# A change to a kernel

A Trainium2 kernel in raw Bass. Each change is traced through the code before it is run; then its result is given, and at the end why.

## The kernel

This version passes the check below. Parts that the changes do not touch are left out, as marked.

~~~python
from contextlib import ExitStack
import numpy as np
import concourse.bass as bass
from concourse import mybir
F32 = mybir.dt.float32
F32R = mybir.dt.float32r
BF16 = mybir.dt.bfloat16
I32 = mybir.dt.int32
U32 = mybir.dt.uint32
U16 = mybir.dt.uint16
ALU = mybir.AluOpType
ACT = mybir.ActivationFunctionType
AX = mybir.AxisListType
P = 128
LEAD = 18
BIG = 4096.0
# ... lines 17 to 22 left out
def done(n):
    return n + (1 + LEAD)
def freed(n, depth):
    return n + (1 + LEAD - depth)
def build_layer(nc, x, src, dst, Wq, bq, Wv, bv, Wg, bg, gamma, beta, out):
    N, D = x.shape
    E = src.shape[0]
    B = D // P
    TILES = -(-N // P)
    FULL = N // P
    TAIL = N - FULL * P
    CHUNKS = -(-E // P)
    GROUPS = -(-CHUNKS // P)
    HIST = -(-CHUNKS // TILES)
    PER_TILE = 18
# ... lines 38 to 41 left out
    COLS = GROUPS * P
    LN_EPS = 1e-5
    NORM_EPS = 1e-10
    QV_STEPS, COS_STEPS, SIN_STEPS, OUT_STEPS = 3, 4, 6, 4
# ... lines 46 to 57 left out
    with ctx:
# ... lines 59 to 64 left out
        nodes = sb("nodes", [P, TILES * D], F32)
        weights = sb("weights", [P, 4, B, D], F32R)
        split = sb("split", [P, 8, D], F32R)
        rows = sb("rows", [P, 4, D], F32R)
        operands = sb("operands", [P, 8, D], F32R)
        stage = sb("stage", [P, 6, D], F32)
        own_rows = sb("own_rows", [P, D], F32)
        combine = sb("combine", [P, D], F32)
        bias = sb("bias", [P, 2, D], F32)
# ... lines 74 to 77 left out
        src_cols = sb("src_cols", [P, COLS], U16)
        dst_cols = sb("dst_cols", [P, COLS], F32)
        index_slots = sb("index_slots", [P, PER_TILE], U32)
        one_hot = sb("one_hot", [P, SPLIT, P], F32R)
        ident = sb("ident", [P, P], F32)
        ident_r = sb("ident_r", [P, P], F32R)
        node_id = sb("node_id", [P, P], F32)
        dst_slots = sb("dst_slots", [P, 2 * PER_TILE], F32)
# ... lines 86 to 88 left out
        row_sum = sb("row_sum", [P, TILES], F32)
        schedule = sb("schedule", [1, 3 * TILES], I32)
        stats = sb("stats", [P, 6, 8], F32)
        moment_sums = sb("moment_sums", [P, 8], F32)
        sums = sb("sums", [P, B, 4], F32R)
        cs = sb("cs", [P, TILES, 4], F32R)
        both_parts = sb("both_parts", [4, 2], F32)
        bn_parts = sb("bn_parts", [P, 3, 6], F32)
        small = sb("small", [P, 16], F32)
        first_node = sb("first_node", [P, TILES], F32)
# ... lines 99 to 127 stand in the diff
                   .bitcast(BF16).rearrange("p (c j) -> p c j", j=P) for h in range(2)]
        DIVW = TILES + 1
        div_base = 2 * HALF[0] * 64
        div_hot = [stage[:, 2:6, :].rearrange("p a d -> p (a d)")
                   [:, div_base + h * HALF[0] * DIVW // 2:div_base + (h + 1) * HALF[0] * DIVW // 2]
                   .bitcast(BF16).rearrange("p (c j) -> p c j", j=DIVW) for h in range(2)]
        iota_bf = sb("iota_bf", [P, P], BF16)
        zero_bf = sb("zero_bf", [P, P], BF16)
        raws = [nodes[:, (32 + n * B) * D:(32 + (n + 1) * B) * D].rearrange("p (k n) -> p k n", n=D)
                for n in range(3)]
        g_hi, g_lo = split[:, 0:4, :], split[:, 4:8, :]
        hi_ring = [split[:, n, :] for n in range(SPLIT)]
        row_ring = [split[:, SPLIT + n, :] if n < 5 else rows[:, n - 5, :] for n in range(RING)]
        def plain(ap):
            return ap.bitcast(F32)
        def tile_of(ap, t, w=D):
            return ap[:, t * w:(t + 1) * w] if isinstance(t, int) else ap[:, bass.ds(t * w, w)]
        def dram_rows(ap, t, r):
            return ap[t * P:t * P + r, :] if isinstance(t, int) else ap[bass.ds(t * P, r), :]
        def column(ap, c):
            return ap[:, c:c + 1] if isinstance(c, int) else ap[:, bass.ds(c, 1)]
        s = {}
        for name in (
# ... lines 151 to 157 stand in the diff
            "q_kept", "angle_ready", "cos_sin_ready", "m_summed", "m_hi", "moment_ready",
            "moment_hi", "sums_kept", "sums_turned", "cs_rounded", "o_products", "o_hi", "o_norm_ready", "o_stats1", "o_squared1", "o_squared2",
            "o_final", "o_scaled2", "dve_chain", "edges_f", "ident_ready", "raw_split",
            "edges_turned", "edges_kept", "limits_ready", "limits_turned", "ranges_ready",
            "ranges_turned", "schedule_ready", "dst_staged", "bins_used", "bins_ready", "g_x_split",
            "degrees_summed", "dinv_ready", "chunk_hot", "chunk_split",
            "extra_split", "gcn_summed", "v_summed", "spread_step", "extremes_turned",
            "factor_spread", "cs_split", "o_split", "o_normed", "o_root1", "o_stats2",
            "o_root2", "variance_linked", "factors_linked", "norm_linked", "mix_linked",
            "affine_linked", "o_factors_linked", "g_raw_loaded", "q_raw_loaded", "v_raw_loaded",
# ... lines 168 to 170 left out
        g_x_loaded = [sem(f"g_x_loaded{n}") for n in range(2)]
        x_loaded = [sem(f"x_loaded{n}") for n in range(3)]
# ... lines 173 to 179 left out
        def wait_apart(eng, semaphore, value):
            value = eng.to_reg(value) if not isinstance(value, int) else value
            eng.wait_ge(s["setup_done"], 1)
# ... lines 183 to 192 left out
        def after_last(n):
            return isinstance(n, int) and n > FULL
        def in_flight(k, i, steps, span):
            for back in (1, 0):
                for j in range(steps):
                    at = k - span * j + PER_TILE * back
                    if exists(i - back) and at >= 0 and not after_last((i - back) * steps + j):
                        yield (i - back) * steps + j, j, at
        @block.sync
        def _(sp):
            sp.wait_ge(s["pads_set"], 1)
            for ap, nat, arrived in ((dst, dst_nat, s["dst_loaded"]), (src, src_nat, s["src_loaded"])):
                view = nat.rearrange("p (g e) -> p g e", e=P)
                whole = (GROUPS - 1) * P
                left = E // P - whole
                sp.dma_start(view[:, 0:GROUPS - 1, :],
                             ap[0:whole * P].rearrange("(g p e) -> p g e", p=P, e=P)).then_inc(arrived, 16)
                sp.dma_start(view[0:left, GROUPS - 1, :],
# ... lines 211 to 225 stand in the diff
                sp.wait_ge(s["g_x_split"], done(t))
# ... lines 227 to 237 stand in the diff
                sp.dma_start(both, xt_view(t)).then_inc(x_loaded[j], 16)
            sp.wait_ge(s["g_summed"], done(FULL))
            for n in range(4):
                sp.wait_ge(xt_stored[n], 16 * len(range(n, TILES, 4)))
            for j in range(QV_STEPS):
                x_load(j, j)
            for t in range(0, TILES):
                sp.wait_ge(s["g_scaled"], t + 1)
                sp.dma_start(dram_rows(table, t, P), tile_of(nodes, t)).then_inc(s["table_written"], 16)
            sp.wait_ge(s["table_written"], 16 * TILES)
            def own_load(seq):
                sp.wait_ge(s["own_added"], freed(seq, 1))
                sp.dma_start(own_rows[:, :], dram_rows(table, seq, P)).then_inc(s["own_loaded"], 16)
            def combine_load(seq):
                sp.wait_ge(s["combined_stored"], seq * 16)
                sp.dma_start(combine[:, :], dram_rows(values, seq, P)).then_inc(s["combine_loaded"], 16)
# ... lines 254 to 271 left out
            def v_load(g, slot, t):
                sp.wait_ge(s["m_split"], freed(g, 2))
                sp.dma_start(stage[:, slot, :], dram_rows(values, t, P)).then_inc(mv_loaded[slot], 16)
# ... lines 275 to 282 left out
            sp.wait_ge(s["v_kept"], done(TILES - 1))
            sp.wait_ge(s["q_biased"], done(TILES - 1))
            sp.dma_start(bias[:, 1, :], row(bg)).then_inc(s["rows_bias_loaded"], 16)
            sp.dma_start(bias[:, 0, :], row(gamma)).then_inc(s["rows_bias_loaded"], 16)
# ... lines 287 to 290 left out
            sp.wait_ge(s["moment_split"], 8)
            sp.dma_start(bias[:, 1, :], row(beta)).then_inc(s["rows_bias_loaded"], 16)
            def out_loads(i, j, r):
# ... lines 294 to 296 left out
                sp.dma_start(stage[:, 2 + j, :], dram_rows(combined, n, P)).then_inc(oc_loaded[j], 16)
                sp.wait_ge(s["o_stats2"], freed(n, 2))
                sp.dma_start(stage[0:r, j % 2, :], dram_rows(x, n, r)).then_inc(ox_loaded[j % 2], 16)
# ... lines 300 to 307 left out
            out_loads(OUT_LOOPS, 0, TAIL)
            sp.wait_ge(o_stored[0], 16 * (OUT_LOOPS + 1))
            for j in range(1, OUT_STEPS):
                sp.wait_ge(o_stored[j], 16 * OUT_LOOPS)
        @block.gpsimd
# ... lines 313 to 318 stand in the diff
                               pattern=[[-1, P]], channel_multiplier=1).then_inc(s["consts_set"], 1)
            pool.iota(node_id[:, :], pattern=[[1, P]], base=0, channel_multiplier=0,
                      allow_small_or_imprecise_dtypes=True)
            pool.iota(iota_bf[:, :], pattern=[[1, P]], base=0, channel_multiplier=0,
                      allow_small_or_imprecise_dtypes=True)
            pool.iota(chunk_id, pattern=[[P, GROUPS]], base=0, channel_multiplier=1,
                      allow_small_or_imprecise_dtypes=True)
            pool.iota(first_node[:, :], pattern=[[P, TILES]], base=0, channel_multiplier=0,
                      allow_small_or_imprecise_dtypes=True)
            pool.memset(zero_bf[:, :], 0.0).then_inc(s["consts_set"], 1)
            pool.sem_inc(s["chunk_indexed"], LEAD)
            pool.sem_inc(s["extra_indexed"], LEAD)
            pool.wait_ge(s["setup_done"], 1)
# ... lines 332 to 334 left out
            def gather_tile(seq):
                first = pool.value_load(column(schedule, seq), min_val=0, max_val=CHUNKS - 1)
                surplus = surplus_of(pool, seq)
                at = seq % 2 * PER_TILE
                if seq >= 2:
                    pool.wait_ge(s["chunk_hot"], done(chunk_number(seq - 2, PER_TILE - 1)))
                pool.tensor_copy(dst_slots[:, at:at + PER_TILE], dst_cols[:, bass.ds(first, PER_TILE)])\
                    .then_inc(s["dst_staged"], 1)
                for k in range(PER_TILE):
                    if k % BATCH == 0:
                        wait_apart(pool, s["chunk_rounded"], freed(chunk_number(seq, k + BATCH - 1), PER_TILE))
                        pool.tensor_copy(index_slots[:, k:k + BATCH], src_cols[:, bass.ds(first + k, BATCH)])\
                            .then_inc(s["chunk_indexed"], 1)
                        pool.wait_ge(s["chunk_indexed"], done(seq * (PER_TILE // BATCH) + k // BATCH))
                    wait_apart(pool, s["chunk_summed"], freed(chunk_number(seq, k), RING))
# ... lines 350 to 353 left out
                with pool.If(surplus > 0):
                    first, end = surplus_range(pool, seq)
                    with pool.Fori(first + PER_TILE, end) as c:
                        had = pool.snap(extras_done)
                        wait_apart(pool, s["extra_summed"], had + LEAD)
                        pool.tensor_copy(extra_index[:, :], column(src_cols, c))\
                            .then_inc(s["extra_indexed"], 1)
                        wait_apart(pool, s["extra_indexed"], had + (1 + LEAD))
                        pool.indirect_dma_start(
                            out=plain(extra_row[:, :]), out_offset=None, in_=table,
# ... lines 364 to 369 left out
        def _(act):
            for name in ("g_x_hi", "g_kept", "chunk_rounded", "q_rect", "q_root",
                         "q_kept", "m_hi", "o_hi", "o_root1", "o_root2", "o_scaled2"):
# ... lines 373 to 382 stand in the diff
                act.wait_ge(s["g_x_turned"], done(t))
                act.wait_ge(s["g_summed"], freed(t, 4))
                act.wait_ge(xt_stored[t % 4], t // 4 * 16)
                act.copy(x_hi, turned).then_inc(s["g_x_hi"], 1)
# ... lines 387 to 400 stand in the diff
                n = chunk_number(seq, k)
                act.wait_ge(landed[k % RING], seq * (16 * PER_TILE // RING) + 16 * (k // RING + 1))
                act.wait_ge(s["chunk_summed"], freed(n, SPLIT))
                act.copy(hi_ring[k % SPLIT], plain(row_ring[k % RING])).then_inc(s["chunk_rounded"], 1)
            def extra_chunks(seq, surplus):
                with act.If(surplus > 0):
                    first, end = surplus_range(act, seq)
                    with act.Fori(first + PER_TILE, end):
# ... lines 409 to 411 left out
                        act.copy(extra_hi[:, :], plain(extra_row[:, :])).then_inc(s["extra_rounded"], 1)
                        act.reg_add(extras_done, extras_done, 1)
            def store_combined(seq):
                if exists(seq):
                    act.wait_ge(s["gcn_combined"], done(seq))
                    act.dma_start(dram_rows(combined, seq, P), combine[:, :]).then_inc(s["combined_stored"], 16)
            def v_store(t, j):
                act.wait_ge(s["v_kept"], done(t))
                act.dma_start(dram_rows(values, t, P), stage[:, 3 + j, :]).then_inc(v_stored[j], 16)
            def q_rectify(t):
                q = tile_of(nodes, t)
                act.wait_ge(s["q_biased"], done(t))
                act.activation(q, q, ACT.Relu).then_inc(s["q_rect"], 1)
            def q_root(t, j):
                act.wait_ge(s["q_stats"], done(t))
                act.activation(stats[:, j, 2:3], stats[:, j, 1:2], ACT.Sqrt, bias=ln_eps).then_inc(s["q_root"], 1)
            def q_normalise(t, j):
                q = tile_of(nodes, t)
                act.wait_ge(s["q_scaled"], done(t))
                act.activation(q, q, ACT.Relu, scale=stats[:, j, 3:4], bias=stats[:, j, 4:5],
                               accum_out=column(row_sum, t)).then_inc(s["q_kept"], 1)
# ... lines 433 to 455 left out
            def m_round(sweep, g, slot, before, t):
                f_hi, v_hi = operands[:, 4 * slot, :], operands[:, 4 * slot + 2, :]
                act.wait_ge(s["m_summed"], freed(g, 2))
# ... lines 459 to 462 left out
            def moments_hi(sweep):
                for b in range(B):
                    act.wait_ge(s["moment_ready"], 4 * sweep + b + 1)
                    act.copy(weights[:, 2 * sweep, b, :], stage[:, 2 + b, :]).then_inc(s["moment_hi"], 1)
# ... lines 467 to 486 left out
            def o_round(n, slot):
                act.wait_ge(s["o_turned"], done(n))
                act.wait_ge(s["o_products"], freed(n, 2))
                act.copy(operands[:, 2 * slot, :], turned_banks[slot][:, :]).then_inc(s["o_hi"], 1)
# ... lines 491 to 498 left out
            def o_last(n, j, r):
# ... lines 500 to 504 left out
                act.dma_start(dram_rows(out, n, r), z).then_inc(o_stored[j], 16)
# ... lines 506 to 530 left out
        def _(dve):
            def linked(name, item, count):
                step = [0]
                def link(ins, apart=False):
                    step[0] += 1
                    ins.then_inc(s[name], 1)
                    if apart:
                        wait_apart(dve, s[name], item * count + step[0])
                    else:
                        dve.wait_ge(s[name], item * count + step[0])
                return link
            link = linked("dve_chain", 0, 0)
            for name in ("g_x_split", "bins_ready", "chunk_split", "own_added", "gcn_combined",
                         "v_kept", "q_biased", "q_stats", "q_scaled", "m_split", "o_split", "o_norm_ready",
# ... lines 545 to 548 left out
            dve.wait_ge(s["consts_set"], 3)
            dve.wait_ge(s["dst_loaded"], 48)
            dve.wait_ge(s["src_loaded"], 48)
            dve.tensor_copy(dst_f, dst_nat).then_inc(s["edges_f"], 1)
# ... lines 553 to 608 stand in the diff
                cols = lambda ap: (ap[:, c0:c0 + count] if isinstance(t, int) else ap[:, bass.ds(c0, count)])
                dve.wait_ge(s["bins_used"], freed(t * 2 + half, 2))
# ... lines 611 to 634 stand in the diff
            dve.wait_ge(s["root_taken"], 1)
            dve.reciprocal(dinv[:, :], dinv[:, :]).then_inc(s["dinv_ready"], 1)
            dve.wait_ge(s["dinv_ready"], 1)
            dve.wait_ge(s["g_kept"], done(FULL))
            for i in range(0, FULL // 4):
                for n in range(4):
                    g = tile_of(nodes, i * 4 + n)
                    dve.tensor_scalar(g, g, column(dinv, i * 4 + n), None, ALU.mult).then_inc(s["g_scaled"], 1)
            g = tile_of(nodes, FULL)
            dve.tensor_scalar(g, g, dinv[:, FULL:FULL + 1], None, ALU.mult).then_inc(s["g_scaled"], 1)
            def chunk(seq, k):
# ... lines 646 to 648 left out
                dve.wait_ge(s["chunk_summed"], freed(n, SPLIT))
                dve.tensor_scalar(one_hot[:, k % SPLIT, :], node_id[:, :], float(seq * P),
                                  column(dst_slots, seq % 2 * PER_TILE + k), ALU.add, ALU.is_equal)\
# ... lines 652 to 655 left out
            def add_own(seq):
                dve.wait_ge(s["combine_loaded"], seq * 16 + 16)
                dve.wait_ge(s["own_loaded"], seq * 16 + 16)
                dve.scalar_tensor_tensor(combine[:, :], own_rows[:, :], column(dinv, seq), combine[:, :],
                                         ALU.mult, ALU.add).then_inc(s["own_added"], 1)
# ... lines 661 to 672 left out
            def combine_tile(seq):
                if exists(seq):
                    dve.wait_ge(s["own_added"], done(seq))
                    dve.wait_ge(s["gcn_summed"], done(seq))
                    dve.scalar_tensor_tensor(combine[:, :], gcn_banks[seq % 2][:, :], column(dinv, seq), combine[:, :],
                                             ALU.mult, ALU.add).then_inc(s["gcn_combined"], 1)
# ... lines 679 to 684 left out
            def v_keep(stores, t, j):
                dve.wait_ge(v_stored[j], stores * 16)
                dve.wait_ge(s["v_summed"], done(t))
                dve.tensor_tensor(stage[:, 3 + j, :], banks[2 + j][:, :], bias[:, 1, :], ALU.add)\
                    .then_inc(s["v_kept"], 1)
            def q_bias(t, j):
                dve.wait_ge(s["q_summed"], done(t))
                dve.tensor_tensor(tile_of(nodes, t), banks[5 + j][:, :], bias[:, 0, :], ALU.add)\
                    .then_inc(s["q_biased"], 1)
# ... lines 694 to 874 left out
        def _(pe):
            for name in ("g_x_turned", "g_summed", "bins_used", "chunk_summed", "gcn_summed",
                         "v_summed", "q_summed", "m_summed", "o_turned", "o_normed", "o_products"):
# ... lines 878 to 881 left out
            def products(out_ap, pairs, start, stop):
                for n, ((a_hi, a_lo), (b_hi, b_lo)) in enumerate(pairs):
                    pe.matmul(out_ap, a_hi, b_hi, start=start and n == 0, stop=False, skip_group_check=True)
                    pe.matmul(out_ap, a_hi, b_lo, start=False, stop=False, skip_group_check=True)
                    last = pe.matmul(out_ap, a_lo, b_hi, start=False, stop=stop and n == len(pairs) - 1,
                                     skip_group_check=True)
# ... lines 888 to 911 stand in the diff
                return last
            def g_turn(t, i, n, r):
                pe.wait_ge(g_x_loaded[n], i * 16 + 16)
                pe.wait_ge(s["g_x_split"], freed(t, 2))
                turn(banks[1 + n], stage[:, n, :], r).then_inc(s["g_x_turned"], 1)
            def bins(t, half):
                pe.wait_ge(s["bins_ready"], done(t * 2 + half))
                for c in range(HALF[half]):
# ... lines 920 to 945 stand in the diff
                slot = k % SPLIT
                if k == 0:
                    pe.wait_ge(s["gcn_combined"], freed(seq, 2))
# ... lines 949 to 953 left out
            def end_tile(seq, surplus):
                with pe.If(surplus > 0):
                    first, end = surplus_range(pe, seq)
                    with pe.Fori(first + PER_TILE, end):
# ... lines 958 to 964 left out
                pe.matmul(gcn_banks[seq % 2][:, 0:8], ident_r[:, :], zeros_r[:, 0:8], start=False, stop=True,
                          skip_group_check=True).then_inc(s["gcn_summed"], 1)
            def x_product(bank_, j, blocks, which):
# ... lines 968 to 995 stand in the diff
            pe.wait_ge(s["spread_step"], 1)
            pe.matmul(banks[3][0:1, 0:P], small[:, 0:1], ident[:, :], start=True, stop=True)
            pe.matmul(banks[3][0:1, P:2 * P], small[:, 1:2], ident[:, :], start=True, stop=True)\
                .then_inc(s["extremes_turned"], 1)
            pe.wait_ge(s["spread_step"], 2)
            pe.matmul(banks[2][:, 0:1], ones[:, :], small[0:1, 6:7], start=True, stop=True)\
                .then_inc(s["factor_spread"], 1)
            def m_products(sweep, slot, t, r, blocks):
                f = operands[0:r, 4 * slot, :], operands[0:r, 4 * slot + 1, :]
                v = operands[0:r, 4 * slot + 2, :], operands[0:r, 4 * slot + 3, :]
                for b in blocks:
# ... lines 1007 to 1013 left out
                    last = products(banks[3 + b][:, :], [(f_b, v)], False, False)
                return last
            def m_rounds(sweep, loops, steps, seq0, span):
# ... lines 1017 to 1020 left out
                for i in range(0, loops):
                    for k in range(PER_TILE):
                        for j in range(steps):
                            at = k - span * j
                            if at == 0:
                                pe.wait_ge(s["m_split"], done(i * steps + (j + sweep * TILES)))
                            if 0 <= at < span:
                                blocks = [at] if span == 4 else ([0, 1], [2], [3])[at]
                                last = m_products(sweep, (j + sweep) % 2, i * steps + j, P, blocks)
                                if at == span - 1:
                                    last.then_inc(s["m_summed"], 1)
# ... lines 1032 to 1035 left out
                pe.wait_ge(s["m_split"], done(FULL + sweep * TILES))
                m_products(sweep, sweep, FULL, TAIL, range(B)).then_inc(s["m_summed"], 1)
            pe.wait_ge(s["v_kept"], done(FULL))
            pe.wait_ge(s["q_biased"], done(FULL))
# ... lines 1040 to 1044 left out
            for b in range(B):
                last = pe.matmul(banks[2][:, 2 * b:2 * b + 2], sum_rows[:, b * P:(b + 1) * P], both_parts[:, :],
                                 start=True, stop=True)
            last.then_inc(s["sums_turned"], 1)
            pe.wait_ge(s["moment_ready"], 4)
            m_rounds(1, SIN_LOOPS, SIN_STEPS, SIN_SEQ, 3)
            def o_turn(n, slot):
                pe.wait_ge(s["o_split"], freed(n, 2))
                pe.wait_ge(s["o_norm_ready"], freed(n, 2))
                turn(turned_banks[slot], tile_of(nodes, n), P).then_inc(s["o_turned"], 1)
            def o_pairs(slot, blocks):
                hi, lo = operands[:, 2 * slot, :], operands[:, 2 * slot + 1, :]
                return [(hi[:, b * P:(b + 1) * P], lo[:, b * P:(b + 1) * P]) for b in blocks]
            def o_norms(n, slot):
                pe.wait_ge(s["o_split"], done(n))
                both = turned_banks[slot]
                for b, (hi, lo) in enumerate(o_pairs(slot, range(B))):
                    pe.matmul(both[:, 0:4], hi, sums[:, b, :], start=b == 0, stop=False, skip_group_check=True)
                    last = pe.matmul(both[:, 0:2], lo, sums[:, b, 0:2], start=False, stop=b == B - 1,
                                     skip_group_check=True)
                last.then_inc(s["o_normed"], 1)
            def o_product(which, slot, blocks):
                pairs = [(f, (weights[:, 2 * which, b, :], weights[:, 2 * which + 1, b, :]))
# ... lines 1068 to 1112 left out
~~~

## The check

Each version is built for the chip and then run in the instruction-level simulator with its race detector on. The run must end, and the outputs must be finite and agree with the reference within bounds. A version can fail by a data race, a semaphore race, a deadlock, NaN or inf, wrong values, a read of memory that it has not written, or a refusal by the build. The simulator fills memory that was never written with NaN and refuses most reads of bytes that still belong to an earlier tile.

## Change 1, to the kernel above

~~~diff
--- before.py
+++ after.py
@@ -99,29 +99,30 @@
         ones = sb("ones", [1, P], F32)
         banks = [bank(f"bank{n}") for n in range(8)]
         gcn_banks = banks[0:2]
+        edge_banks = banks[6], banks[7], banks[0], banks[4]
         sum_rows = stage[0:4, 2, :]
         turned_banks = banks[2], banks[7]
         ln_eps = small[:, 15:16]
-        scratch = nodes[:, 0:16 * COLS]
         part = lambda n, w=COLS: nodes[:, n * COLS:n * COLS + w]
         dst_nat = part(0).bitcast(I32)
         src_nat = part(1).bitcast(I32)
-        dst_f = part(2)
-        src_f = part(3)
-        dst_i = part(4).bitcast(I32)
-        mod_i = part(5).bitcast(I32)
-        div_i = part(6).bitcast(I32)
-        neg = part(7)
-        bias_raw = part(8, D)
-        bins = stage[:, 2, :]
-        chunk_id = nodes[:, 9 * COLS:9 * COLS + GROUPS]
-        limit = nodes[:, 10 * COLS:10 * COLS + TILES]
-        grid = nodes[:, 11 * COLS:11 * COLS + TILES * GROUPS].rearrange("p (t g) -> p t g", g=GROUPS)
-        ext = nodes[:, 12 * COLS:12 * COLS + 2 * GROUPS]
-        lim_lo = nodes[:, 13 * COLS:13 * COLS + TILES]
-        lim_hi = nodes[:, 13 * COLS + 64:13 * COLS + 64 + TILES]
-        col = nodes[:, 14 * COLS:14 * COLS + 8]
-        dst_mod = combine[:, :].bitcast(BF16)[:, 0:COLS]
+        src_f = part(2)
+        dst_i = part(3).bitcast(I32)
+        mod_i = part(4).bitcast(I32)
+        div_i = part(5).bitcast(I32)
+        late = 25 * D
+        dst_f = nodes[:, late:late + COLS]
+        neg = nodes[:, late + COLS:late + 2 * COLS]
+        misc = nodes[:, late + 2 * COLS:late + 3 * COLS]
+        bias_raw = nodes[:, late + 3 * COLS:late + 3 * COLS + D]
+        chunk_id = misc[:, 0:GROUPS]
+        limit = misc[:, 8:8 + TILES]
+        ext = misc[:, 64:64 + 2 * GROUPS]
+        col = misc[:, 80:88]
+        lim_lo = misc[:, 96:96 + TILES]
+        lim_hi = misc[:, 160:160 + TILES]
+        grid = misc[:, 256:256 + TILES * GROUPS].rearrange("p (t g) -> p t g", g=GROUPS)
+        dst_mod = nodes[:, 47 * D:47 * D + COLS]
         dst_div = own_rows[:, :].bitcast(BF16)[:, 0:COLS]
         HALF = (-(-HIST // 2), HIST // 2)
         mod_hot = [stage[:, 2:6, :].rearrange("p a d -> p (a d)")[:, h * HALF[0] * 64:(h + 1) * HALF[0] * 64]
@@ -151,7 +152,7 @@
             "setup_done", "pads_set", "dst_loaded", "src_loaded", "bias_loaded", "g_x_turned",
             "g_scaled", "table_written", "own_added", "own_loaded", "combined_stored",
             "combine_loaded", "m_split", "v_kept", "q_biased", "rows_bias_loaded",
-            "moment_split", "o_turned", "consts_set", "chunk_indexed", "extra_indexed",
+            "moment_split", "o_turned", "consts_set", "columns_ready", "chunk_indexed", "extra_indexed",
             "chunk_rounded", "chunk_summed", "extra_landed", "extra_summed", "raw_rounded",
             "g_summed", "g_x_hi", "g_kept", "degrees_kept", "root_taken", "extra_rounded",
             "gcn_combined", "q_summed", "q_rect", "q_stats", "q_root", "q_scaled",
@@ -211,15 +212,20 @@
                              ap[whole * P:(whole + left) * P].rearrange("(p e) -> p e", e=P)).then_inc(arrived, 16)
                 sp.dma_start(view[left:left + 1, GROUPS - 1, 0:E - E // P * P],
                              ap[E // P * P:E].rearrange("(p e) -> p e", p=1)).then_inc(arrived, 16)
-            for raw, weight, arrived in zip(raws, (Wg, Wq, Wv), ("g_raw_loaded", "q_raw_loaded", "v_raw_loaded")):
+            def g_load(n, t, r):
+                sp.wait_ge(s["g_x_turned"], freed(t, 2))
+                sp.dma_start(stage[0:r, n, :], dram_rows(x, t, r)).then_inc(g_x_loaded[n], 16)
+            def raw_load(raw, weight, arrived):
                 sp.dma_start(raw, weight.rearrange("(k p) n -> p k n", p=P)).then_inc(s[arrived], 16)
+            raw_load(raws[0], Wg, "g_raw_loaded")
+            g_load(0, 0, P)
+            g_load(1, 1, P)
+            raw_load(raws[1], Wq, "q_raw_loaded")
+            raw_load(raws[2], Wv, "v_raw_loaded")
             row = lambda v: v.rearrange("(a n) -> a n", a=1).to_broadcast([P, D])
             sp.dma_start(bias[:, 0, :], row(bq)).then_inc(s["bias_loaded"], 16)
             sp.dma_start(bias[:, 1, :], row(bv)).then_inc(s["bias_loaded"], 16)
             sp.dma_start(bias_raw, row(bg)).then_inc(s["bias_loaded"], 16)
-            def g_load(n, t, r):
-                sp.wait_ge(s["g_x_turned"], freed(t, 2))
-                sp.dma_start(stage[0:r, n, :], dram_rows(x, t, r)).then_inc(g_x_loaded[n], 16)
             def xt_view(t):
                 return dram_rows(turned_x, t, P).rearrange("p (l d) -> p l d", d=D)
             def xt_store(t):
@@ -227,11 +233,9 @@
                 both = plain(operands[:, :, :]).rearrange("p (l n) d -> p l n d", l=2)[:, :, t % 4, :]
                 sp.dma_start(xt_view(t), both).then_inc(xt_stored[t % 4], 16)
             for t in range(0, TILES):
-                g_load(t % 2, t, TAIL if t == FULL else P)
-                if t >= 2:
-                    xt_store(t - 2)
-            xt_store(FULL - 1)
-            xt_store(FULL)
+                if t + 2 < TILES:
+                    g_load(t % 2, t + 2, TAIL if t + 2 == FULL else P)
+                xt_store(t)
             def x_load(t, j):
                 sp.wait_ge(s["q_summed"], freed(t, QV_STEPS))
                 both = plain(operands[:, 0:6, :]).rearrange("p (l n) d -> p l n d", l=2)[:, :, j, :]
@@ -313,6 +317,7 @@
         def _(pool):
             pool.memset(dst_nat, -1)
             pool.memset(src_nat, 0).then_inc(s["pads_set"], 1)
+            pool.memset(nodes[:, 47 * D + COLS:], 0.0)
             pool.memset(ident[:, :], 0.0).then_inc(s["consts_set"], 1)
             pool.wait_ge(s["consts_set"], 1)
             pool.affine_select(out=ident[:, :], in_=ident[:, :], compare_op=ALU.not_equal, fill=1.0, base=0,
@@ -373,10 +378,10 @@
                 act.sem_inc(s[name], LEAD)
             extras_done = act.alloc_register("act_extras")
             act.reg_mov(extras_done, 0)
-            for n, (name, hi) in enumerate((("g_raw_loaded", g_hi), ("q_raw_loaded", weights[:, 0, :, :]),
-                                            ("v_raw_loaded", weights[:, 2, :, :]))):
+            def round_weight(n, name, hi):
                 act.wait_ge(s[name], 16)
                 act.copy(hi, raws[n]).then_inc(s["raw_rounded"], 1)
+            round_weight(0, "g_raw_loaded", g_hi)
             def g_step(t, n, r):
                 turned = banks[1 + n][:, :].rearrange("p (b c) -> p b c", c=P)[:, :, 0:r]
                 x_hi = operands[:, t % 4, :].rearrange("p (b c) -> p b c", c=P)[:, :, 0:r]
@@ -387,14 +392,24 @@
             def g_keep(t, n, r):
                 act.wait_ge(s["g_summed"], done(t))
                 act.copy(tile_of(nodes, t)[0:r, :], banks[3 + n][0:r, :]).then_inc(s["g_kept"], 1)
-            act.wait_ge(s["setup_done"], 1)
-            for i in range(0, FULL // 2):
-                g_step(i * 2, 0, P)
-                g_step(i * 2 + 1, 1, P)
-                g_keep(i * 2, 0, P)
-                g_keep(i * 2 + 1, 1, P)
-            g_step(FULL, 0, P)
-            g_keep(FULL, 0, P)
+            g_step(0, 0, P)
+            g_step(1, 1, P)
+            for t in range(0, TILES):
+                if t + 2 < TILES:
+                    g_step(t + 2, t % 2, TAIL if t + 2 == FULL else P)
+                if t == 2:
+                    round_weight(1, "q_raw_loaded", weights[:, 0, :, :])
+                if t == 4:
+                    round_weight(2, "v_raw_loaded", weights[:, 2, :, :])
+                if t == 0:
+                    act.wait_ge(s["columns_ready"], 1)
+                if t == 25:
+                    act.wait_ge(s["setup_done"], 1)
+                if t == 32:
+                    act.wait_ge(s["raw_split"], 1 + 2 * B)
+                if t == FULL:
+                    act.wait_ge(s["bins_ready"], done(2 * FULL + 1))
+                g_keep(t, t % 2, TAIL if t == FULL else P)
             act.wait_ge(s["degrees_kept"], 1)
             act.activation(dinv[:, :], dinv[:, :], ACT.Sqrt).then_inc(s["root_taken"], 1)
             def chunk(seq, k):
@@ -553,56 +568,75 @@
             dve.tensor_copy(src_f, src_nat).then_inc(s["edges_f"], 1)
             dve.tensor_copy(ident_r[:, :], ident[:, :]).then_inc(s["ident_ready"], 1)
             dve.memset(plain(zeros_r[:, :]), 0.0).then_inc(s["ident_ready"], 1)
-            dve.memset(row_sum[:, :], 0.0)
             dve.memset(ln_eps, LN_EPS)
             dve.memset(ones[:, :], 1.0).then_inc(s["ident_ready"], 1)
-            def split_weight(n, hi, lo):
-                dve.wait_ge(s["raw_rounded"], n + 1)
-                dve.tensor_tensor(lo, raws[n], plain(hi), ALU.subtract).then_inc(s["raw_split"], 1)
-            split_weight(0, g_hi, g_lo)
-            for g in range(2 * GROUPS):
-                half = slice((g // 2) * P, (g // 2 + 1) * P)
-                dve.wait_ge(s["edges_turned"], g + 1)
-                dve.tensor_copy((src_cols if g % 2 else dst_cols)[:, half], banks[1 + g % 2][:, 0:P])\
-                    .then_inc(s["edges_kept"], 1)
-            dve.wait_ge(s["edges_kept"], 2 * GROUPS)
-            link(dve.tensor_copy(dst_i, dst_cols[:, :]))
-            link(dve.tensor_scalar(mod_i, dst_i, P - 1, None, ALU.bitwise_and))
-            link(dve.tensor_scalar(div_i, dst_i, 7, None, ALU.arith_shift_right))
-            link(dve.tensor_copy(dst_mod, mod_i))
-            link(dve.tensor_copy(dst_div, div_i))
+            for n, ap in enumerate((dst_cols, src_cols)):
+                dve.wait_ge(s["edges_turned"], 2 * n + 1)
+                dve.tensor_copy(ap[:, 0:B * P], edge_banks[2 * n][:, :]).then_inc(s["edges_kept"], 1)
+                dve.wait_ge(s["edges_turned"], 2 * n + 2)
+                dve.tensor_copy(ap[:, B * P:COLS], edge_banks[2 * n + 1][:, 0:COLS - B * P]).then_inc(s["edges_kept"], 1)
+                if n == 0:
+                    dve.wait_ge(s["edges_kept"], 2)
+                    link(dve.tensor_copy(dst_i, dst_cols[:, :]))
+                    link(dve.tensor_scalar(mod_i, dst_i, P - 1, None, ALU.bitwise_and))
+                    link(dve.tensor_scalar(div_i, dst_i, 7, None, ALU.arith_shift_right))
+                    link(dve.tensor_copy(dst_mod, mod_i))
+                    link(dve.tensor_copy(dst_div, div_i))
+            dve.wait_ge(s["edges_kept"], 4)
+            dve.memset(row_sum[:, :], 0.0).then_inc(s["columns_ready"], 1)
+            dve.wait_ge(s["raw_rounded"], 1)
+            dve.tensor_tensor(g_lo, raws[0], plain(g_hi), ALU.subtract).then_inc(s["raw_split"], 1)
             nat = dst_f.rearrange("p (g e) -> p g e", e=P)
-            link(dve.tensor_scalar(neg, dst_f, 0.0, 65536.0, ALU.is_lt, ALU.mult))
-            link(dve.tensor_tensor(neg, neg, dst_f, ALU.add))
-            link(dve.tensor_reduce(ext[:, 0:GROUPS], neg.rearrange("p (g e) -> p g e", e=P), AX.X, ALU.min))
-            link(dve.tensor_reduce(ext[:, GROUPS:], nat, AX.X, ALU.max))
             wide = [P, TILES, GROUPS]
             across = lambda ap: ap.unsqueeze(1).to_broadcast(wide)
             down = lambda ap: ap.unsqueeze(2).to_broadcast(wide)
-            link(dve.tensor_tensor(grid, across(ext[:, GROUPS:]), down(first_node[:, :]), ALU.is_ge))
-            link(dve.tensor_scalar(small[:, 0:GROUPS], chunk_id, BIG, None, ALU.subtract))
-            link(dve.tensor_tensor(grid, grid, across(small[:, 0:GROUPS]), ALU.mult))
-            link(dve.tensor_reduce(lim_lo, grid, AX.X, ALU.min))
-            link(dve.tensor_scalar(limit, first_node[:, :], float(P), None, ALU.add))
-            link(dve.tensor_tensor(grid, across(ext[:, 0:GROUPS]), down(limit), ALU.is_lt))
-            link(dve.tensor_scalar(small[:, 0:GROUPS], chunk_id, 1.0, None, ALU.add))
-            link(dve.tensor_tensor(grid, grid, across(small[:, 0:GROUPS]), ALU.mult))
-            dve.tensor_reduce(lim_hi, grid, AX.X, ALU.max).then_inc(s["limits_ready"], 1)
-            dve.wait_ge(s["limits_turned"], 1)
-            link(dve.tensor_reduce(col[0:TILES, 0:1], banks[1][0:TILES, 0:P], AX.X, ALU.min))
-            link(dve.tensor_reduce(col[0:TILES, 1:2], banks[1][0:TILES, P:2 * P], AX.X, ALU.max))
-            link(dve.tensor_scalar(col[0:TILES, 0:1], col[0:TILES, 0:1], BIG, float(CHUNKS - 1), ALU.add, ALU.min))
-            link(dve.tensor_scalar(col[0:TILES, 2:3], col[0:TILES, 0:1], float(PER_TILE), None, ALU.add))
-            link(dve.tensor_tensor(col[0:TILES, 1:2], col[0:TILES, 1:2], col[0:TILES, 2:3], ALU.max))
-            dve.tensor_tensor(col[0:TILES, 3:4], col[0:TILES, 1:2], col[0:TILES, 2:3], ALU.subtract)\
-                .then_inc(s["ranges_ready"], 1)
-            dve.wait_ge(s["ranges_turned"], 1)
-            dve.tensor_copy(schedule[:, :], banks[2][0:1, 0:3 * TILES]).then_inc(s["schedule_ready"], 1)
-            dve.wait_ge(s["schedule_ready"], 1)
-            dve.wait_ge(s["bias_loaded"], 48)
-            dve.tensor_tensor(bias[:, 1, :], bias[:, 1, :], bias_raw, ALU.add).then_inc(s["setup_done"], 1)
-            split_weight(1, weights[:, 0, :, :], weights[:, 1, :, :])
-            split_weight(2, weights[:, 2, :, :], weights[:, 3, :, :])
+            def between_tiles(t):
+                if t == 1:
+                    link(dve.tensor_scalar(neg, dst_f, 0.0, 65536.0, ALU.is_lt, ALU.mult))
+                if t == 2:
+                    link(dve.tensor_tensor(neg, neg, dst_f, ALU.add))
+                if t == 3:
+                    link(dve.tensor_reduce(ext[:, 0:GROUPS], neg.rearrange("p (g e) -> p g e", e=P), AX.X, ALU.min))
+                if t == 4:
+                    link(dve.tensor_reduce(ext[:, GROUPS:], nat, AX.X, ALU.max))
+                if t == 5:
+                    link(dve.tensor_tensor(grid, across(ext[:, GROUPS:]), down(first_node[:, :]), ALU.is_ge))
+                if t == 6:
+                    link(dve.tensor_scalar(small[:, 0:GROUPS], chunk_id, BIG, None, ALU.subtract))
+                    link(dve.tensor_tensor(grid, grid, across(small[:, 0:GROUPS]), ALU.mult))
+                if t == 7:
+                    link(dve.tensor_reduce(lim_lo, grid, AX.X, ALU.min))
+                    link(dve.tensor_scalar(limit, first_node[:, :], float(P), None, ALU.add))
+                if t == 8:
+                    link(dve.tensor_tensor(grid, across(ext[:, 0:GROUPS]), down(limit), ALU.is_lt))
+                    link(dve.tensor_scalar(small[:, 0:GROUPS], chunk_id, 1.0, None, ALU.add))
+                if t == 9:
+                    link(dve.tensor_tensor(grid, grid, across(small[:, 0:GROUPS]), ALU.mult))
+                if t == 10:
+                    dve.tensor_reduce(lim_hi, grid, AX.X, ALU.max).then_inc(s["limits_ready"], 1)
+                if t == 12:
+                    dve.wait_ge(s["limits_turned"], 1)
+                    link(dve.tensor_reduce(col[0:TILES, 0:1], banks[6][0:TILES, 0:P], AX.X, ALU.min))
+                    link(dve.tensor_reduce(col[0:TILES, 1:2], banks[6][0:TILES, P:2 * P], AX.X, ALU.max))
+                if t == 13:
+                    link(dve.tensor_scalar(col[0:TILES, 0:1], col[0:TILES, 0:1], BIG, float(CHUNKS - 1), ALU.add, ALU.min))
+                    link(dve.tensor_scalar(col[0:TILES, 2:3], col[0:TILES, 0:1], float(PER_TILE), None, ALU.add))
+                if t == 14:
+                    link(dve.tensor_tensor(col[0:TILES, 1:2], col[0:TILES, 1:2], col[0:TILES, 2:3], ALU.max))
+                    dve.tensor_tensor(col[0:TILES, 3:4], col[0:TILES, 1:2], col[0:TILES, 2:3], ALU.subtract)\
+                        .then_inc(s["ranges_ready"], 1)
+                if t == 16:
+                    dve.wait_ge(s["ranges_turned"], 1)
+                    dve.tensor_copy(schedule[:, :], banks[7][0:1, 0:3 * TILES]).then_inc(s["schedule_ready"], 1)
+                if t == 17:
+                    dve.wait_ge(s["schedule_ready"], 1)
+                    dve.wait_ge(s["bias_loaded"], 48)
+                    dve.tensor_tensor(bias[:, 1, :], bias[:, 1, :], bias_raw, ALU.add).then_inc(s["setup_done"], 1)
+                if 18 <= t < 18 + 2 * B:
+                    n, b = 1 + (t - 18) // B, (t - 18) % B
+                    dve.wait_ge(s["raw_rounded"], n + 1)
+                    dve.tensor_tensor(weights[:, 2 * n - 1, b, :], raws[n][:, b, :], plain(weights[:, 2 * n - 2, b, :]),
+                                      ALU.subtract).then_inc(s["raw_split"], 1)
             def bins(t, half):
                 c0 = t * HIST + half * HALF[0]
                 count = HALF[half]
@@ -611,24 +645,24 @@
                 dve.tensor_tensor(div_hot[half][:, 0:count, 0:TILES],
                                   iota_bf[:, 0:TILES].unsqueeze(1).to_broadcast([P, count, TILES]),
                                   cols(dst_div).unsqueeze(2).to_broadcast([P, count, TILES]), ALU.is_equal)
-                dve.tensor_tensor(mod_hot[half][:, 0:count, :],
-                                  iota_bf[:, :].unsqueeze(1).to_broadcast([P, count, P]),
-                                  cols(dst_mod).unsqueeze(2).to_broadcast([P, count, P]), ALU.is_equal)\
-                    .then_inc(s["bins_ready"], 1)
+                for c in range(count):
+                    last = dve.tensor_scalar(mod_hot[half][:, c, :], iota_bf[:, :], column(dst_mod, c0 + c), None,
+                                             ALU.is_equal)
+                last.then_inc(s["bins_ready"], 1)
             def g_split(t, n, r):
                 turned = banks[1 + n][:, :].rearrange("p (b c) -> p b c", c=P)[:, :, 0:r]
                 x_hi = operands[:, t % 4, :].rearrange("p (b c) -> p b c", c=P)[:, :, 0:r]
                 x_lo = operands[:, 4 + t % 4, :].rearrange("p (b c) -> p b c", c=P)[:, :, 0:r]
                 dve.wait_ge(s["g_x_hi"], done(t))
                 dve.tensor_tensor(x_lo, turned, plain(x_hi), ALU.subtract).then_inc(s["g_x_split"], 1)
-            for i in range(0, FULL // 2):
-                for n in range(2):
-                    g_split(i * 2 + n, n, P)
-                    bins(i * 2 + n, 0)
-                    bins(i * 2 + n, 1)
-            g_split(FULL, 0, P)
-            bins(FULL, 0)
-            bins(FULL, 1)
+            g_split(0, 0, P)
+            g_split(1, 1, P)
+            for t in range(0, TILES):
+                bins(t, 0)
+                if t + 2 < TILES:
+                    g_split(t + 2, t % 2, TAIL if t + 2 == FULL else P)
+                bins(t, 1)
+                between_tiles(t)
             dve.wait_ge(s["degrees_summed"], 1)
             dve.tensor_scalar(dinv[:, :], banks[5][:, 0:TILES], 1.0, 1e-12, ALU.add, ALU.max)\
                 .then_inc(s["degrees_kept"], 1)
@@ -888,24 +922,26 @@
                 return last
             pe.wait_ge(s["consts_set"], 3)
             pe.wait_ge(s["edges_f"], 2)
-            for g in range(2 * GROUPS):
-                if g >= 2:
-                    pe.wait_ge(s["edges_kept"], g - 1)
-                source = src_f if g % 2 else dst_f
-                pe.transpose(banks[1 + g % 2][:, 0:P], source[:, (g // 2) * P:(g // 2 + 1) * P], ident[:, :])\
-                    .then_inc(s["edges_turned"], 1)
-            pe.wait_ge(s["limits_ready"], 1)
-            pe.matmul(banks[1][0:TILES, 0:P], lim_lo, ident[:, :], start=True, stop=True)
-            pe.matmul(banks[1][0:TILES, P:2 * P], lim_hi, ident[:, :], start=True, stop=True)\
-                .then_inc(s["limits_turned"], 1)
-            pe.wait_ge(s["ranges_ready"], 1)
-            pe.matmul(banks[2][0:1, 0:TILES], col[0:TILES, 0:1], ident[0:TILES, 0:TILES], start=True, stop=True)
-            pe.matmul(banks[2][0:1, TILES:2 * TILES], col[0:TILES, 1:2], ident[0:TILES, 0:TILES],
-                      start=True, stop=True)
-            pe.matmul(banks[2][0:1, 2 * TILES:3 * TILES], col[0:TILES, 3:4], ident[0:TILES, 0:TILES],
-                      start=True, stop=True).then_inc(s["ranges_turned"], 1)
-            pe.wait_ge(s["setup_done"], 1)
+            for n, source in enumerate((dst_f, src_f)):
+                for g in range(GROUPS):
+                    last = pe.transpose(edge_banks[2 * n + g // B][:, g % B * P:(g % B + 1) * P],
+                                        source[:, g * P:(g + 1) * P], ident[:, :])
+                    if g in (B - 1, GROUPS - 1):
+                        last.then_inc(s["edges_turned"], 1)
             pe.wait_ge(s["ident_ready"], 3)
+            def between_tiles(t):
+                if t == 12:
+                    pe.wait_ge(s["limits_ready"], 1)
+                    pe.matmul(banks[6][0:TILES, 0:P], lim_lo, ident[:, :], start=True, stop=True)
+                    pe.matmul(banks[6][0:TILES, P:2 * P], lim_hi, ident[:, :], start=True, stop=True)\
+                        .then_inc(s["limits_turned"], 1)
+                if t == 16:
+                    pe.wait_ge(s["ranges_ready"], 1)
+                    pe.matmul(banks[7][0:1, 0:TILES], col[0:TILES, 0:1], ident[0:TILES, 0:TILES], start=True, stop=True)
+                    pe.matmul(banks[7][0:1, TILES:2 * TILES], col[0:TILES, 1:2], ident[0:TILES, 0:TILES],
+                              start=True, stop=True)
+                    pe.matmul(banks[7][0:1, 2 * TILES:3 * TILES], col[0:TILES, 3:4], ident[0:TILES, 0:TILES],
+                              start=True, stop=True).then_inc(s["ranges_turned"], 1)
             def turn(bank_, x_in, r):
                 for b in range(B):
                     last = pe.transpose(bank_[:, b * P:b * P + r], x_in[0:r, b * P:(b + 1) * P], ident[0:r, 0:r])
@@ -920,26 +956,28 @@
                     last = pe.matmul(banks[5][:, 0:TILES], mod_hot[half][:, c, :], div_hot[half][:, c, 0:TILES],
                                      start=False, stop=False, skip_group_check=True)
                 last.then_inc(s["bins_used"], 1)
-            def g_product(t, n, r):
+            def g_product(t, n, r, blocks):
+                pairs = [((operands[:, t % 4, b * P:b * P + r], operands[:, 4 + t % 4, b * P:b * P + r]),
+                          (g_hi[:, b, :], g_lo[:, b, :])) for b in blocks]
+                return products(banks[3 + n][0:r, :], pairs, blocks[0] == 0, blocks[-1] == B - 1)
+            def g_tile(t, n, r):
                 pe.wait_ge(s["g_x_split"], done(t))
+                if t + 2 < TILES:
+                    g_turn(t + 2, (t + 2) // 2, n, TAIL if t + 2 == FULL else P)
                 pe.wait_ge(s["g_kept"], freed(t, 2))
-                pairs = [((operands[:, t % 4, b * P:b * P + r], operands[:, 4 + t % 4, b * P:b * P + r]),
-                          (g_hi[:, b, :], g_lo[:, b, :])) for b in range(B)]
-                products(banks[3 + n][0:r, :], pairs, True, True).then_inc(s["g_summed"], 1)
+                g_product(t, n, r, [0, 1])
+                bins(t, 0)
+                g_product(t, n, r, [2, 3]).then_inc(s["g_summed"], 1)
+                bins(t, 1)
+                between_tiles(t)
+            g_turn(0, 0, 0, P)
+            g_turn(1, 0, 1, P)
             pe.wait_ge(s["raw_split"], 1)
+            pe.wait_ge(s["edges_kept"], 4)
             pe.matmul(banks[5][:, 0:TILES], zero_bf[:, :], zero_bf[:, 0:TILES], start=True, stop=False,
                       skip_group_check=True)
-            for i in range(0, FULL // 2):
-                g_turn(i * 2, i, 0, P)
-                g_turn(i * 2 + 1, i, 1, P)
-                for n in range(2):
-                    g_product(i * 2 + n, n, P)
-                    bins(i * 2 + n, 0)
-                    bins(i * 2 + n, 1)
-            g_turn(FULL, FULL // 2, 0, P)
-            g_product(FULL, 0, P)
-            bins(FULL, 0)
-            bins(FULL, 1)
+            for t in range(0, TILES):
+                g_tile(t, t % 2, TAIL if t == FULL else P)
             pe.matmul(banks[5][:, 0:TILES], zero_bf[:, :], zero_bf[:, 0:TILES], start=False, stop=True,
                       skip_group_check=True).then_inc(s["degrees_summed"], 1)
             def chunk(seq, k):
@@ -968,28 +1006,36 @@
                 pairs = [((operands[:, j, b * P:(b + 1) * P], operands[:, 3 + j, b * P:(b + 1) * P]),
                           (weights[:, which, b, :], weights[:, which + 1, b, :])) for b in blocks]
                 return products(bank_[:, :], pairs, blocks[0] == 0, blocks[-1] == B - 1)
+            def qv_step(t, j, at):
+                if at == 0:
+                    pe.wait_ge(x_loaded[j], t // QV_STEPS * 16 + 16)
+                    pe.wait_ge(s["v_kept"], freed(t, QV_STEPS))
+                    pe.wait_ge(s["q_biased"], freed(t, QV_STEPS))
+                    x_product(banks[2 + j], j, [0, 1], 2)
+                if at == 1:
+                    x_product(banks[2 + j], j, [2, 3], 2).then_inc(s["v_summed"], 1)
+                if at == 2:
+                    x_product(banks[5 + j], j, [0, 1], 0)
+                if at == 3:
+                    x_product(banks[5 + j], j, [2], 0)
+                if at == 4:
+                    x_product(banks[5 + j], j, [3], 0).then_inc(s["q_summed"], 1)
             def qv_round(i, steps):
+                if i == 0:
+                    for j in range(steps):
+                        for at in range(5):
+                            qv_step(j, j, at)
                 for k in range(PER_TILE):
                     for j in range(steps):
-                        t, at = i * QV_STEPS + j, k - 6 * j
-                        if at == 0:
-                            pe.wait_ge(x_loaded[j], i * 16 + 16)
-                            pe.wait_ge(s["v_kept"], freed(t, QV_STEPS))
-                            pe.wait_ge(s["q_biased"], freed(t, QV_STEPS))
-                            x_product(banks[2 + j], j, [0, 1], 2)
-                        if at == 1:
-                            x_product(banks[2 + j], j, [2, 3], 2).then_inc(s["v_summed"], 1)
-                        if at == 2:
-                            x_product(banks[5 + j], j, [0, 1], 0)
-                        if at == 3:
-                            x_product(banks[5 + j], j, [2], 0)
-                        if at == 4:
-                            x_product(banks[5 + j], j, [3], 0).then_inc(s["q_summed"], 1)
+                        if i > 0:
+                            qv_step(i * QV_STEPS + j, j, k - 6 * j)
                     if k == AHEAD:
                         surplus = surplus_of(pe, i)
                     chunk(i, k)
                 end_tile(i, surplus)
-            pe.wait_ge(s["raw_split"], 3)
+            pe.wait_ge(s["raw_split"], 1 + 2 * B)
+            pe.wait_ge(s["g_kept"], done(FULL))
+            pe.wait_ge(s["degrees_kept"], 1)
             for i in range(0, QV_LOOPS):
                 qv_round(i, QV_STEPS)
             qv_round(QV_LOOPS, 1)
~~~

### Trace

1. Hunks in order.
 - Layout: `edge_banks` = banks 6, 7, 0, 4. The scratch views of `nodes` are repacked at `part(0..5)`, `late = 25*D` and `misc`. `dst_mod` becomes fp32 at `47*D`, no longer in `combine`.
 - Semaphores: `columns_ready` is added.
 - SP: the first two `g_load` go up among the raw loads, and the loop loads t+2 and then stores t.
 - Pool: memset of `nodes[:, 47*D + COLS:]`.
 - ACT: weight rounding is spread out, `g_step` runs two tiles ahead, and waits stand at t = 0, 25, 32 and FULL.
 - DVE: batched edge copies, setup in `between_tiles`, and `mod_hot` made per column by `tensor_scalar`.
 - PE: batched transposes, `g_tile` with split products, and `qv_round` hoisting its steps at i = 0.

2. Sizes. `B*P` = D gives D = 512 with B = 4. The loops by 4 over FULL, the trailing `qv_round(QV_LOOPS, 1)` and the slice past `47*D + COLS` fit TILES = 49, FULL = 48. The second edge bank holds `COLS - B*P` columns, so GROUPS is 5 to 8; the non-empty memset excludes 8 at 49 tiles. GROUPS = 7, COLS = 896, HIST = 16 are used as a working case, since the input sizes are not printed.

3. Do the views overlap? `part(0..5)` ends at 5376, inside tile 10. `late` = 12800; `bias_raw` ends at 12800 + 2688 + 512 = 16000, below `raws` at 16384, which end at 22528. `dst_mod` is 24064 to 24960, and the memset covers 24960 to 25088. In `misc`: chunk_id 0–7, limit 8–57, ext 64–78, col 80–88, lim_lo 96–145, lim_hi 160–209, grid 256–599. Nothing overlaps.

4. Does `g_keep(0..10)` overwrite live scratch? ACT waits `columns_ready` 1 at t = 0. DVE raises it after `edges_kept` 4 and after every `link` of `dst_i`, `mod_i`, `div_i`, `dst_mod`, `dst_div`. PE's reads of `src_f` precede `edges_turned` 4, which DVE waited on. That closes tiles 0 to 10.

5. Tiles 25–31 hold dst_f, neg, misc and bias_raw. At t = 25 ACT waits `setup_done`, raised in DVE's `between_tiles(17)` after the `bias_raw` read. PE's reads of lim_lo, lim_hi and col come before `limits_turned` and `ranges_turned`, which DVE awaited at 12 and 16. For tiles 32–43, `raw_split` >= 1 + 2B = 9 is reached at DVE t = 25 (18 + 8 - 1), after all three raws are read.

6. Is `dst_mod` overwritten too soon? `g_keep(47)` writes columns 24064–24575, chunk columns 0–511, but the `bins_ready` wait stands only at t == FULL. Chunk column 511 is read by `bins(31, 1)` (31*16 + 8 + 7). `g_keep(47)` waits `g_summed` done(47), and PE reached that only after `bins(46, 1)` waited `bins_ready` done(93). Those reads are therefore finished. Columns 512–895 lie in tile 48, and `done(2 * FULL + 1)` = 116 means all 98 halves were made. The suspicion fails.

7. Tail rows: `g_scaled` for tile FULL reads 128 rows while `g_keep(48)` writes TAIL rows. The other rows hold `dst_mod` in columns 0–383 and the Pool's zeros in 384–511, all written and finite. The memset precedes the Pool instructions that raise `consts_set`. The Trainium skill says each Q7 core takes instructions in strict FIFO and an instruction completes only when all eight cores are done, so `consts_set` 3 covers it.

8. Edge banks: the transposes raise `edges_turned` at g = 3 and g = 6 of each source, giving 1, 2, 3, 4, which match `2*n + 1` and `2*n + 2`. PE's early `g_turn(0)` and `g_turn(1)` use banks 1 and 2, not edge banks. Bank 4 is next written by `g_product(1)`, after PE's `pe.wait_ge(s["edges_kept"], 4)`. Banks 6 and 7 are rewritten at t = 12 and 16, also after it. The skill makes any two engines in one bank and quadrant a collision; these waits separate them.

9. First trips. SP loads tiles 0 and 1 at `freed(0,2)` = 17 and 18, both met by PE's LEAD. PE turns 0 and 1, then waits `raw_split` 1. ACT rounds g and copies hi for 0 and 1; DVE makes g_lo, splits 0 and 1, then `bins(0,0)`. PE's `g_tile(0)` turns tile 2 before waiting on bins, so DVE's `g_split(2)` between its two bins gets its hi from ACT. ACT's `g_step(2)` needs `g_summed` freed(2,4) = 17, met by the lead. No cycle appears.

10. Middle trip t = 12. DVE has split 14 and made both bins before waiting `limits_turned`; PE reaches its matmuls after those bins, with `limits_ready` given at DVE t = 10. At 16, `ranges_ready` came at 14. ACT's `g_step(14)` needs `g_summed(10)` and `xt_stored[2]` >= 48; SP issued `xt_store(10)`, the third on that slot, two iterations earlier.

11. Last trip. At loop t = 46 all engines handle tile 48 with TAIL. ACT's wait on 116 needs DVE `bins(48,1)`, which needs `bins_used` freed(97,2) = 114, the use of half 95 in PE's tile 47. PE's tile 48 needs `g_kept(46)`. None needs `g_keep(48)`, so this ends. `g_x_loaded` counts match: tile t+2 waits `(t + 2)//2*16 + 16`, and each load follows the turn of the previous occupant.

12. New `tensor_scalar`: bf16 iota in, fp32 `[P, 1]` pointer `column(dst_mod, c0 + c)`, bf16 out, all SBUF. The skill permits a pointer scalar at its own dtype. The last column index is 783 < 896. The semaphore sits on the last of 8 writes; VectorE is strict FIFO, so it covers the earlier seven. `freed(t*2+half, 2)` still guards both buffers.

13. Split product: start is only on block 0, then `bins` writes bank 5, then blocks [2, 3] continue bank 3+n. A start clears bits only in its own bank, so the interleaving keeps both sums. The limits and ranges starts touch banks 6 and 7 only.

14. PE's removed `setup_done` wait: does `surplus_of(pe, i)` read `schedule` unordered? PE waits `raw_split` 9, which DVE raises after waiting `schedule_ready` at t = 17. That covers the schedule. ACT passes `setup_done` at t = 25.

15. `qv_round(0)` runs three tiles before any chunk. `v_kept` and `q_biased` freed(0..2, 3) are met by LEAD, and `x_load(0..2)` are issued before the table writes. Banks 2–7 are free: `g_kept` done(FULL), `degrees_kept` 1 and `g_x_split` cover their readers. DVE's later writes to `stage[:, 3 + j]` wait `v_summed`, after PE's last bins read. The consumer loops are left out, but earlier increments cannot starve their waits.

16. The riskiest new access is `g_keep(47)` and `g_keep(48)` over `dst_mod`. It is closed by PE's in-order bins for 47 and by `act.wait_ge(s["bins_ready"], done(2 * FULL + 1))` for 48. No fault was found on the printed lines. What remains uncertain is the unseen code and the inferred sizes. The forecast is a pass.

Verdict before the run: it passes the check (chance of passing: 83 in 100).

### Result

The version passed the check. It also gave the right result on a Trainium2 chip.

## Why change 1 passed

A near version read memory that it had not written, or went out of bounds:

~~~text
RuntimeError: Attempt to read data for sbuf tensor nodes (id: 6) accessed memory that's partially uninitialized
~~~

From that version to this one:

~~~diff
--- before.py
+++ after.py
@@ -318,4 +318,5 @@
             pool.memset(dst_nat, -1)
             pool.memset(src_nat, 0).then_inc(s["pads_set"], 1)
+            pool.memset(nodes[:, 47 * D + COLS:], 0.0)
             pool.memset(ident[:, :], 0.0).then_inc(s["consts_set"], 1)
             pool.wait_ge(s["consts_set"], 1)
~~~

The change could most easily have broken at the last tile of `nodes`. The old ACT code ended with `g_keep(FULL, 0, P)`, so all 128 rows of tile FULL were written. The new loop calls `g_keep(t, t % 2, TAIL if t == FULL else P)`, which copies only `[0:r, :]`, so rows from TAIL up keep what was there. DVE still scales the whole tile with `dve.tensor_scalar(g, g, dinv[:, FULL:FULL + 1], None, ALU.mult)`, and SP stores 128 rows.

With the inferred D = 512, COLS = 896 and 49 tiles, tile FULL spans 24576 to 25088. `dst_mod` at `47*D` fills it only up to 24960, on every partition. The last 128 columns have no other printed writer in rows TAIL to 127 before that `tensor_scalar` reads them.

`pool.memset(nodes[:, 47 * D + COLS:], 0.0)` writes exactly those. It precedes the Pool's `consts_set` increments, and DVE waits `consts_set` 3.

The near version lacks only that line and stopped on `nodes` being "partially uninitialized". The reader is likely this `tensor_scalar`; the message names no instruction. The deciding rule, that a VectorE read like this one must cover only written bytes, is the checker's, and the message states it.

The trace in hindsight. The forecast was right. Step 7 decided it: it set the 128 rows that `g_scaled` reads against the TAIL rows that `g_keep(48)` writes, and covered the rest with `dst_mod` in columns 0–383 and zeros in 384–511. Step 16 ranked the overwrite of `dst_mod` above this read, although the near run shows the memset was load-bearing. Step 2's GROUPS = 7 and HIST = 16 are a working case; the sizes are not printed. Step 14 rested on the unprinted body of `surplus_of`, and step 15's remark on consumer loops on left-out lines. The pass settles, for the simulator, the doubts about unseen code; the separate chip run gave the right result.

To carry over. When a copy into a shared buffer is narrowed to the tail's rows, check whether later operations still read the full tile, and find who writes each remaining column of those rows, including any strip that a reused scratch view leaves uncovered.
